# A change to a kernel

A Trainium2 kernel in Tile for eight cores. Each change is traced through the code before it is run; then its result is given, and at the end why.

## The inputs

From the reference program:

~~~python
kernel_name = 'mk_seq_postln_d1_jaxref_r4_d93ed7'
~~~

The reference program's inputs, by name, type and shape, before any split over the cores:

~~~text
L0_attn_x: bfloat16 [2, 2048, 256]
L0_attn_w_dw: bfloat16 [256, 3]
L0_attn_w_pw: bfloat16 [256, 256]
L0_attn_w_qkv: bfloat16 [768, 256]
L0_attn_w_o: bfloat16 [256, 256]
L0_attn_w_gate: bfloat16 [256, 256]
L0_attn_b_gate: bfloat16 [256]
L0_attn_ln_g: bfloat16 [256]
L0_attn_ln_b: bfloat16 [256]
L0_attn_w_moe_gate: bfloat16 [4, 256]
L0_attn_w1: bfloat16 [4, 1024, 256]
L0_attn_b1: bfloat16 [4, 1024]
L0_attn_w2: bfloat16 [4, 256, 1024]
L0_attn_b2: bfloat16 [4, 256]
L0_ffn_W_router: bfloat16 [256, 8]
L0_ffn_b_router: bfloat16 [8]
L0_ffn_W1: bfloat16 [8, 256, 1024]
L0_ffn_b1: bfloat16 [8, 1024]
L0_ffn_W2: bfloat16 [8, 1024, 256]
L0_ffn_b2: bfloat16 [8, 256]
~~~

## The kernel

This version passes the check below. Parts that the changes do not touch are left out, as marked.

~~~python
import numpy as np
import ml_dtypes
import concourse.bass as bass
from concourse import mybir
from concourse.libnrt import PhysicalAddress, logical_to_physical_core_id
from concourse.kernels.custom_comms.operand import get_peer_info
BF = mybir.dt.bfloat16
F32 = mybir.dt.float32
I32 = mybir.dt.int32
U32 = mybir.dt.uint32
ACT = mybir.ActivationFunctionType
ALU = mybir.AluOpType
AX = mybir.AxisListType
ENGT = mybir.EngineType
NOSYNC = mybir.DependencyInfo(mybir.DependencyClass.NoSync, mybir.DependencyReason.DATA)
ALL8 = [list(range(8))]
NPBF = ml_dtypes.bfloat16
T = 512
NB = 4
D = 256
HB = 2
HT = 256
def input_shard_spec():
    return {
        "L0_attn_w1": (("core_a", "core_b"), "hbm", None),
        "L0_attn_w2": (("core_a", "core_b"), None, "hbm"),
    }
def _tables():
# ... lines 29 to 35 left out
    cs = np.zeros((4, 128, 2, T), np.float32)
# ... lines 37 to 44 left out
    ident = np.eye(128)
    z = np.zeros((128, 128))
    rot = np.zeros((128, 128))
# ... lines 48 to 51 left out
    con1 = np.concatenate(
        [np.tile(causal, (1, 4)), np.tile((causal - 1) * 1e30, (1, 4)), bd, bd], axis=1
# ... lines 54 to 65 left out
    even = ((d // 16) % 2 == 0).astype(np.float32)
    conf = np.concatenate([ident, np.arange(8)[None, :].repeat(128, 0)], axis=1).astype(np.float32)
    pc = np.zeros((8, 128, 12), np.float32)
# ... lines 69 to 76 left out
def _peer(arm, q):
    ph = logical_to_physical_core_id(arm.logical - arm.logical % 8 + q, arm.node_id_4)
    return PhysicalAddress.from_phys(ph, node_id=arm.node_id_4)
def _engines(src, dst):
    return bin(get_peer_info(src, dst).peer_dma_mask).count("1")
def kernel(tc, ins, outs):
    from contextlib import ExitStack
    with ExitStack() as es:
        _body(tc, ins, outs, es)
def _body(tc, ins, outs, es):
    from contextlib import ExitStack
    nc = tc.nc
    V, S, G, PE = nc.vector, nc.scalar, nc.gpsimd, nc.tensor
# ... lines 90 to 98 left out
    ps = es.enter_context(tc.psum_pool(name="ps", bufs=1))
    def ct(shape, dt, name, tag=None):
        return cp.tile(shape, dt, name=name, tag=tag or name)
    def wt(shape, dt, name, tag=None, bufs=2):
        return wk.tile(shape, dt, name=name, tag=tag or name, bufs=bufs)
    def pmm(shape, dt=F32):
        return ps.tile(shape, dt, name="mm", tag="mm", bufs=3)
    turns = {"tr": 0, "acc": 0}
    def pone(name, i, shape, dt=F32):
        return ps.tile(shape, dt, name=name + str(i), tag=name + str(i), bufs=1)
    def ptr(shape, dt=BF):
        turns["tr"] ^= 1
        return pone("tr", turns["tr"], shape, dt)
    def pacc(shape, dt=F32):
        turns["acc"] ^= 1
        return pone("acc", turns["acc"], shape, dt)
    def pfa(shape, dt=F32):
        return ps.tile(shape, dt, name="fa", tag="fa", bufs=1)
    def behind(m, first):
        tc.add_manual_dep(m.ins, first.ins.name, NOSYNC, reason="first write of the bank")
# ... lines 119 to 121 left out
    nc.scalar.dma_start(out=idt[:], in_=id_d[:, :])
    x_tok = ct([128, NB, D], BF, "x_tok")
    nc.sync.dma_start(out=x_tok[:], in_=x[bass.ds(pid * T, T), :].rearrange("(b p) d -> p b d", p=128))
    wpn = ct([128, 2, D], BF, "wpn")
# ... lines 126 to 131 left out
    nc.scalar.dma_start(out=wqn[:], in_=ins["L0_attn_w_qkv"].rearrange("(b p) d -> p b d", p=128))
    pc = ct([128, 12], F32, "pc")
    nc.sync.dma_start(out=pc[:], in_=pc_d[bass.ds(pid * 128, 128), :])
    w1s = ct([128, 4, D], BF, "w1s")
    nc.sync.dma_start(out=w1s[:], in_=ins["L0_attn_w1"].rearrange("a (b p) d -> p (a b) d", p=128))
    cs = ct([128, 2, T], BF, "cs")
    nc.sync.dma_start(out=cs[:].rearrange("p a t -> p (a t)"), in_=cs_d[bass.ds((pid % 4) * 128, 128), :])
    w2s = ct([128, 2, 512], BF, "w2s")
    nc.sync.dma_start(out=w2s[:], in_=ins["L0_attn_w2"].rearrange("a (k p) f -> p (a k) f", p=128))
    con1 = ct([128, 1296], BF, "con1")
    nc.sync.dma_start(out=con1[:], in_=con1_d[:, :])
    won = ct([128, 2, D], BF, "won")
    nc.sync.dma_start(out=won[:], in_=ins["L0_attn_w_o"].rearrange("(b p) d -> p b d", p=128))
    wgn = ct([128, 2, D], BF, "wgn")
    nc.sync.dma_start(out=wgn[:], in_=ins["L0_attn_w_gate"].rearrange("(b p) d -> p b d", p=128))
    bg = ct([128, D], BF, "bg")
    G.memset(bg[:], 0.0)
# ... lines 149 to 169 left out
    nc.sync.dma_start(out=br_b[:], in_=ins["L0_ffn_b_router"].rearrange("(a d) -> a d", a=1).to_broadcast([128, 8]))
    ident = idt[:, 0:128]
    rot = idt[:, 128:256]
    cmask = con1[:, 0:512]
    negm = con1[:, 512:1024]
# ... lines 175 to 182 left out
    iota8 = conf[:, 128:136]
    hm0, hm1 = pc[:, 0:1], pc[:, 1:2]
    even, odd = pc[:, 2:3], pc[:, 3:4]
    rmask = pc[:, 4:12]
    zbf = ct([128, 512], BF, "zbf")
    V.memset(zbf[:], 0.0)
    nhalf = ct([128, 2], F32, "nhalf")
    V.memset(nhalf[:], -0.5)
    va = ct([128, NB, 16, 17], BF, "va")
    G.memset(va[:].rearrange("p b h m -> p (b h m)"), 1.0)
    manual = ExitStack()
    manual.enter_context(tc.manual_schedule(engines={ENGT.PE, ENGT.Activation, ENGT.DVE}))
    wdf = ct([128, 2, 3], F32, "wdf")
    wpd = ct([128, 3, 2, D], BF, "wpd")
    wqT = ct([128, 2, 768], BF, "wqT", "wqT")
    wrT = ct([128, 2, 512], BF, "wrT")
    xT = ct([128, 2, 515], BF, "xT", "xT")
    x1T = ct([128, 2, 513], BF, "x1T")
    wsh = ct([128, 2, 1024], BF, "wsh")
    W8a = ct([128, 8, 1024], BF, "W8a")
    W8b = ct([128, 8, 1024], BF, "W8b")
    qT = ct([128, 2, T], BF, "qT", "qT")
    kT = ct([128, 2, T], BF, "kT")
    kTm = ct([128, 2, 2, T], BF, "kTm", "kTm")
    kt = ct([128, NB, D], BF, "kt", "kt")
    snd = ct([128, 34], F32, "snd")
    rcv = ct([128, 8, 34], F32, "rcv")
    woT = ct([128, 2, D], BF, "woT")
    wgT = ct([128, 2, D], BF, "wgT")
    vc = ct([128, 128], F32, "vc")
    wmg = ct([128, 2, 4], BF, "wmg")
    wr = ct([128, 2, 8], F32, "wr")
    br = ct([128, 8], F32, "br")
    wheel = [0]
    def bank(shape, dt=F32):
        wheel[0] += 1
        return (pmm, pmm, pmm, ptr, ptr)[wheel[0] % 5](shape, dt)
    def keep(n):
        w = pfa([128, 512])
        for _ in range(n):
            PE.matmul(w[:], zbf[:, 0:128], zbf[:], start=True, stop=True)
    keep(10)
    V.tensor_copy(wdf[:], wdw[:])
    pw = [ptr([128, 2, 128]) for _ in range(2)]
    for k in range(2):
        for b in range(2):
            PE.transpose(pw[k][:, b, :], wpn[:, b, k * 128 : k * 128 + 128], ident)
    px = [pmm([128, NB, 128], BF) for _ in range(2)]
    for k in range(2):
        for b in range(NB):
            PE.transpose(px[k][:, b, :], x_tok[:, b, k * 128 : k * 128 + 128], ident)
    ph = pmm([128, 2, 4], BF)
    for k in range(2):
        PE.transpose(ph[:, k, 0:3], x_h[0:3, k * 128 : k * 128 + 128], ident[0:3, 0:3])
    for j in range(3):
        V.tensor_scalar(wpd[:, j, 0, :], pw[0][:].rearrange("p b t -> p (b t)"), wdf[:, 0, j : j + 1], None, ALU.mult)
        S.activation(wpd[:, j, 1, :], pw[1][:].rearrange("p b t -> p (b t)"), ACT.Copy, scale=wdf[:, 1, j : j + 1])
    V.tensor_copy(xT[:, 0, 3:515], px[0][:].rearrange("p b t -> p (b t)"))
    S.copy(xT[:, 1, 3:515], px[1][:].rearrange("p b t -> p (b t)"))
    V.tensor_scalar(xT[:, :, 0:3], ph[:, :, 0:3], hm0, None, ALU.mult)
    def qkw(which, mat, bank_):
        lo = which * 2
        tp = bank_([128, 2, 2, 128], F32)
        for k in range(2):
            for b in range(2):
                PE.matmul(tp[:, k, b, :], wqn[:, lo + b, k * 128 : k * 128 + 128], mat, start=True, stop=True)
        return tp
    def qkw_e(which, dst, tp, eng):
        lo = which * 2
        eng(dst[:, :, lo * 128 : lo * 128 + 256], tp[:].rearrange("p k b t -> p k (b t)"))
    keep(3)
    k0, k1 = qkw(1, ident, pacc), qkw(1, rot, pacc)
    qkw_e(1, wqT, k0, V.tensor_copy)
    qkw_e(1, wrT, k1, S.copy)
    keep(2)
    def share(i):
        tp = [ptr([128, 512]) for _ in range(2)]
        for h in range(2):
            for u in range(4):
                if i == 0:
                    src = w1s[:, u, h * 128 : h * 128 + 128]
                else:
                    fb, k = divmod(h * 4 + u, 2)
                    src = w2s[:, k, fb * 128 : fb * 128 + 128]
                PE.transpose(tp[h][:, u * 128 : u * 128 + 128], src, ident)
        return tp
    def share_e(i, tp):
        V.tensor_copy(wsh[:, i, 0:512], tp[0][:])
        S.copy(wsh[:, i, 512:1024], tp[1][:])
    def share_send(i):
        dst = (W8a, W8b)[i]
        with tc.collective(replica_groups=ALL8, shared_outs=[dst[:]], sems=1) as cc:
            inc = cc.remote_dma_broadcast_einops(dst[:], wsh[:, i, :], remote_sem=cc.sems[0], repeat="R p f -> S p R f")
            cc.wait_inc(cc.sems[0], inc, acquire=[dst[:]])
    def conv(c0, n, m):
        p_ = pmm([128, 257])
        for k in range(2):
            for j in range(3):
                PE.matmul(p_[:, 0:n], wpd[:, j, k, m * 128 : m * 128 + 128], xT[:, k, c0 + j : c0 + j + n], start=(k == 0 and j == 0), stop=False)
        PE.matmul(p_[:, 0:n], ident, xT[:, m, c0 + 2 : c0 + 2 + n], start=False, stop=True)
        (S.copy if m == 0 else V.tensor_copy)(x1T[:, m, c0 : c0 + n], p_[:, 0:n])
    conv(0, 257, 0)
    sh0 = share(0)
    share_e(0, sh0)
    share_send(0)
    conv(0, 257, 1)
    conv(257, 256, 0)
    conv(257, 256, 1)
    def proj(which, c, mat, bank_):
        off = which * 256 + c * 128
        p_ = bank_([128, T], F32)
        for k in range(2):
            PE.matmul(p_[:], mat[:, k, off : off + 128], x1T[:, k, 1:513], start=(k == 0), stop=(k == 1))
        return p_
    def rope(pp, dst, between):
        t0, t1, z, p1c, zp, ez = {}, {}, {}, {}, {}, {}
        for c in range(2):
            t0[c] = wt([128, T], BF, "rp0", None, 4)
            V.tensor_tensor(t0[c][:], pp[c, 0][:], cs[:, 0, :], ALU.mult)
            p1c[c] = wt([128, T], BF, "rp1", None, 3)
            S.copy(p1c[c][:], pp[c, 1][:])
        for c in range(2):
            t1[c] = wt([128, T], BF, "rpt")
            V.tensor_tensor(t1[c][:], p1c[c][:], cs[:, 1, :], ALU.mult)
            z[c] = wt([128, T], BF, "rpz")
            V.tensor_tensor(z[c][:], t0[c][:], t1[c][:], ALU.add)
        between()
        for c in range(2):
            zm = wt([128, T], BF, "rpm")
            V.tensor_scalar(zm[:], z[c][:], 0.0, None, ALU.min)
            zp[c] = wt([128, T], BF, "rpp")
            S.activation(zp[c][:], z[c][:], ACT.Relu)
            ez[c] = wt([128, T], BF, "rpe")
            S.activation(ez[c][:], zm[:], ACT.Exp)
        for c in range(2):
            V.tensor_tensor(dst[:, c, :], zp[c][:], ez[c][:], ALU.add)
    pk = {}
    pk[0, 0], pk[0, 1] = proj(1, 0, wqT, pmm), proj(1, 0, wrT, pmm)
    pk[1, 0], pk[1, 1] = proj(1, 1, wqT, pmm), proj(1, 1, wrT, pacc)
    v0 = qkw(2, ident, pacc)
    qkw_e(2, wqT, v0, S.copy)
    pv = []
    for h in range(2):
        p_ = ptr([128, 2, D], F32)
        for i in range(2):
            b = h * 2 + i
            for k in range(2):
                PE.matmul(p_[:, i, :], x1T[:, k, 1 + b * 128 : 129 + b * 128], wqT[:, k, 512:768], start=(k == 0), stop=(k == 1))
        pv.append(p_)
    rope(pk, kT, lambda: None)
    for h in range(2):
        S.copy(va[:, h * 2 : h * 2 + 2, :, 0:16], pv[h][:].rearrange("p b (h m) -> p b h m", m=16))
    q0, q1 = qkw(0, ident, pacc), qkw(0, rot, pacc)
    qkw_e(0, wqT, q0, V.tensor_copy)
    qkw_e(0, wrT, q1, S.copy)
    h1c = wt([128, 2], F32, "h1c")
    V.tensor_scalar(h1c[:], x1T[:, :, 0], hm0, None, ALU.mult)
    V.scalar_tensor_tensor(x1T[:, :, 0], x1T[:, :, 1], hm1, h1c[:], ALU.mult, ALU.add)
    for c in range(2):
        G.tensor_scalar(kTm[:, 0, c, :], kT[:, c, :], even, None, ALU.mult)
        G.tensor_scalar(kTm[:, 1, c, :], kT[:, c, :], odd, None, ALU.mult)
    tk = [ptr([128, 2, 2, 128]) for _ in range(2)]
    for h in range(2):
        for i in range(2):
            for c in range(2):
                PE.transpose(tk[h][:, i, c, :], kT[:, c, (h * 2 + i) * 128 : (h * 2 + i) * 128 + 128], ident)
    V.tensor_copy(kt[:, 0:2].rearrange("p b d -> p (b d)"), tk[0][:].rearrange("p b c t -> p (b c t)"))
    S.copy(kt[:, 2:4].rearrange("p b d -> p (b d)"), tk[1][:].rearrange("p b c t -> p (b c t)"))
    pq = {}
    pq[0, 0], pq[0, 1] = proj(0, 0, wqT, pmm), proj(0, 0, wrT, pmm)
    def state(n):
        p_ = pacc([128, 2, 136])
        for c in range(2):
            for b in range(n):
                PE.matmul(p_[:, c, :], kt[:, b, c * 128 : c * 128 + 128], va[:, b, c * 8 : c * 8 + 8, :].rearrange("p h m -> p (h m)"), start=(b == 0), stop=(b == n - 1))
        return p_
    p_ = state(NB)
    stm = wt([128, 272], F32, "stm", bufs=1)
    V.tensor_tensor(stm[:], p_[:].rearrange("p c f -> p (c f)"), bd2, ALU.mult)
    V.tensor_reduce(snd[:].rearrange("p (c m) -> p c m", c=2), stm[:].rearrange("p (c h m) -> p c m h", c=2, m=17), AX.X, ALU.add)
    with tc.collective(replica_groups=ALL8, shared_outs=[rcv[:]], sems=1) as cc:
        inc = cc.remote_dma_broadcast_einops(rcv[:], snd[:], remote_sem=cc.sems[0], repeat="R p f -> S p R f")
        cc.wait_inc(cc.sems[0], inc, acquire=[rcv[:]])
    pq[1, 0], pq[1, 1] = proj(0, 1, wqT, pmm), proj(0, 1, wrT, pacc)
    sl = ct([128, 3, 272], BF, "sl", "wqn")
    def prefix(j):
        p_ = state(j + 1)
        V.tensor_tensor(sl[:, j, :], p_[:].rearrange("p c f -> p (c f)"), bd2, ALU.mult)
    rope(pq, qT, lambda: None)
    sh1 = share(1)
    share_e(1, sh1)
    share_send(1)
    prefix(0)
    for src, dst, sc in ((wgn, wgT, 1.0), (won, woT, 0.5)):
        tp = ptr([128, 2, 2, 128])
        for k in range(2):
            for b in range(2):
                PE.transpose(tp[:, k, b, :], src[:, b, k * 128 : k * 128 + 128], ident)
        S.activation(dst[:].rearrange("p k e -> p (k e)"), tp[:].rearrange("p k b t -> p (k b t)"), ACT.Copy, scale=sc)
    dT = ct([128, 2, T], BF, "dT", "w1s")
    G.tensor_tensor(dT[:], x1T[:, :, 1:513], x1T[:, :, 0:512], ALU.subtract)
    gate = ct([128, NB, D], BF, "gate", "w2s")
    def gates_(h):
        p_ = pfa([128, 2, D])
        for i in range(2):
            b = h * 2 + i
            for k in range(2):
                PE.matmul(p_[:, i, :], dT[:, k, b * 128 : b * 128 + 128], wgT[:, k, :], start=(k == 0), stop=False)
            PE.matmul(p_[:, i, :], ones_r0, bg[:], start=False, stop=True)
        S.activation(gate[:, h * 2 : h * 2 + 2, :].rearrange("p b d -> p (b d)"), p_[:].rearrange("p b d -> p (b d)"), ACT.Tanh, scale=0.5)
    x2 = ct([128, NB, D], F32, "x2")
    tp = ptr([128, 128])
    PE.transpose(tp[:], vr[:], ident)
    S.copy(vc[:], tp[:])
    S.copy(wmg[:], tp[:, 116:124].rearrange("p (e k) -> p k e", k=2))
    G.tensor_copy(wr[:], wr_b[:])
    G.tensor_copy(br[:], br_b[:])
    hT = ct([128, 2, T], BF, "hT", "xT")
    gw = ct([128, NB, 4], F32, "gw")
    acc = ct([128, NB, D], F32, "acc")
    gwp = ct([128, NB, 128], BF, "gwp")
    G.memset(gwp[:].rearrange("p b e -> p (b e)"), 0.0)
    def rstd(mv, n):
        rs = wt([128, n], F32, "brs%d" % n)
        V.tensor_scalar(rs[:], mv, 1e-5, None, ALU.add)
        G.tensor_tensor(rs[:], rs[:], nhalf[:, 0:n], ALU.pow)
        return rs
    def stats(mv, src):
        st = wt([128, 6], F32, "bst")
        V.bn_stats(st[:], src)
        V.bn_aggr(mv, st[:])
    A = {}
    def hold(n):
        for _ in range(n):
            yield
    def blk(b):
        return slice(b * 128, b * 128 + 128)
    def scores(b, groups, bank, soft):
        bs = blk(b)
        if ("sT", b) not in A:
            A["sT", b] = wt([128, 4, 512], BF, "sT", "st4", 4)
        sT = A["sT", b]
        P_ = {i: bank([128, 4, 128], F32) for i in groups}
        for i in groups:
            if i in soft:
                PE.matmul(P_[i][:].rearrange("p a t -> p (a t)"), ident, negm, start=True, stop=False, skip_group_check=True)
        for i in groups:
            for c in range(2):
                for j in range(2):
                    PE.matmul(P_[i][:, c * 2 + j, :], kTm[32 * i : 32 * i + 32, j, c, bs], qT[32 * i : 32 * i + 32, c, bs], start=i not in soft, stop=True, skip_group_check=True)
        for i in groups:
            p_ = P_[i][:].rearrange("p a t -> p (a t)")
            if i in soft:
                S.activation(sT[:, i, :], p_, ACT.Relu)
            else:
                V.tensor_tensor(sT[:, i, :], p_, cmask, ALU.mult)
    sp = ct([128, 272], BF, "sp")
    def before():
        rw = wt([128, 8, 34], F32, "stm", bufs=1)
        V.tensor_tensor(rw[:], rcv[:], rmask.unsqueeze(2).to_broadcast([128, 8, 34]), ALU.mult)
        pre = wt([128, 34], F32, "pre")
        V.tensor_reduce(pre[:], rw[:].rearrange("p r m -> p m r"), AX.X, ALU.add)
        for c in range(2):
            V.tensor_tensor(
                sp[:, c * 136 : c * 136 + 136].rearrange("p (h m) -> p h m", m=17),
                bd2[:, 0:136].rearrange("p (h m) -> p h m", m=17),
                pre[:, c * 17 : c * 17 + 17].unsqueeze(1).to_broadcast([128, 8, 17]),
                ALU.mult,
            )
    w1f = ct([128, 16, 1024], BF, "w1f")
# ... lines 453 to 458 left out
    def values(b, bank):
        bs = blk(b)
        sT = A["sT", b]
        av = bank([128, 272], F32)
        first = PE.matmul(av[:], ident, zbf[:, 0:272], start=True, stop=False, skip_group_check=True)
        if b > 0:
            for c in range(2):
                PE.matmul(av[:, c * 136 : c * 136 + 136], qT[:, c, bs], sl[:, b - 1, c * 136 : c * 136 + 136], start=False, stop=False, skip_group_check=True)
        for i in range(4):
            for c in range(2):
                for j in range(2):
                    h = c * 8 + i * 2 + j
                    PE.matmul(av[:, h * 17 : h * 17 + 17], sT[:, i, (c * 2 + j) * 128 : (c * 2 + j) * 128 + 128], va[:, b, h, :], start=False, stop=False, skip_group_check=True)
        for c in range(2):
            PE.matmul(av[:, c * 136 : c * 136 + 136], qT[:, c, bs], sp[:, c * 136 : c * 136 + 136], start=False, stop=(c == 1), skip_group_check=True)
        A["av", b] = av
    def divide(b):
        avv = A["av", b][:].rearrange("p (h m) -> p h m", m=17)
        rd = wt([128, 16], F32, "rd")
        V.tensor_scalar(rd[:], avv[:, :, 16], 1e-6, None, ALU.add)
        V.reciprocal(rd[:], rd[:])
        at = wt([128, 16, 16], BF, "at")
        V.tensor_tensor(at[:], avv[:, :, 0:16], rd[:].unsqueeze(2).to_broadcast([128, 16, 16]), ALU.mult)
        A["at", b] = at
    def turn_at(b):
        at = A["at", b]
        tp = ptr([128, 2, 128])
        for k in range(2):
            PE.transpose(tp[:, k, :], at[:].rearrange("p h m -> p (h m)")[:, k * 128 : k * 128 + 128], ident)
        A["ap", b] = tp
    def turned_at(b, copy):
        aT = wt([128, 2, 128], BF, "aT")
        copy(aT[:], A["ap", b][:])
        A["aT", b] = aT
    def project(b, bank):
        aT = A["aT", b]
        po = bank([128, 2, D], F32)
        for k in range(2):
            PE.matmul(po[:, 1, k * 128 : k * 128 + 128], x1T[:, k, 1 + b * 128 : 129 + b * 128], ident, start=True, stop=True, skip_group_check=True)
        for k in range(2):
            PE.matmul(po[:, 0, :], aT[:, k, :], woT[:, k, :], start=(k == 0), stop=(k == 1), skip_group_check=True)
        A["po", b] = po
    def residual(hf, part):
        b0 = hf * HB
        if part == 0:
            A["go"] = [wt([128, D], F32, "go", "rpz") for _ in range(2)]
            A["mv", hf] = wt([128, 2, 2], F32, "bmv")
            A["st"] = [wt([128, 6], F32, "bst") for _ in range(2)]
        for i in range(2):
            b = b0 + i
            po, go, st = A["po", b], A["go"][i], A["st"][i]
            if part == 0:
                V.scalar_tensor_tensor(go[:], gate[:, b, :], 1.0, po[:, 0, :], ALU.add, ALU.mult)
            elif part == 1:
                V.tensor_tensor(x2[:, b, :], go[:], po[:, 1, :], ALU.add)
            elif part == 2:
                V.bn_stats(st[:], x2[:, b, :])
            else:
                V.bn_aggr(A["mv", hf][:, i, :], st[:])
    def scale(hf):
        mv = A["mv", hf]
        rs = rstd(mv[:, :, 1], 2)
        nb = wt([128, 2], F32, "nb")
        V.scalar_tensor_tensor(nb[:], mv[:, :, 0], -1.0, rs[:], ALU.mult, ALU.mult)
        A["rs", hf], A["nb", hf] = rs, nb
    def hidden(b, eng):
        hf, i = divmod(b, 2)
        rs, nb = A["rs", hf], A["nb", hf]
        xh = wt([128, D], BF, "xh")
        if eng is S:
            S.activation(xh[:], x2[:, b, :], ACT.Identity, bias=nb[:, i : i + 1], scale=rs[:, i : i + 1])
        else:
            V.tensor_scalar(xh[:], x2[:, b, :], rs[:, i : i + 1], nb[:, i : i + 1], ALU.mult, ALU.add)
        A["xh", b] = xh
    def hidden_t(b):
        xh = A["xh", b]
        tp = ptr([128, 2, 128])
        for k in range(2):
            PE.transpose(tp[:, k, :], xh[:, k * 128 : k * 128 + 128], ident)
        A["xp", b] = tp
    def hidden_e(b, eng):
        bs, tp = blk(b), A["xp", b]
        for k in range(2):
            if eng is S:
                S.activation(hT[:, k, bs], tp[:, k, :], ACT.Identity, bias=vc[:, 114 + k : 115 + k], scale=vc[:, 112 + k : 113 + k])
            else:
                V.tensor_scalar(hT[:, k, bs], tp[:, k, :], vc[:, 112 + k : 113 + k], vc[:, 114 + k : 115 + k], ALU.mult, ALU.add)
    def gating(hf):
        b0 = hf * HB
        bb = slice(b0, b0 + 2)
        lp = pfa([128, 2, 4], F32)
        for i in range(2):
            for k in range(2):
                PE.matmul(lp[:, i, :], hT[:, k, (b0 + i) * 128 : (b0 + i) * 128 + 128], wmg[:, k, :], start=(k == 0), stop=(k == 1))
        yield
        mx = wt([128, 2], F32, "mx")
        V.tensor_reduce(mx[:], lp[:], AX.X, ALU.max)
        lg = wt([128, 2, 4], F32, "lg")
        V.tensor_tensor(lg[:], lp[:], mx[:].unsqueeze(2).to_broadcast([128, 2, 4]), ALU.subtract)
        yield from hold(3)
        th = wt([128, 2, 4], F32, "th")
        S.activation(th[:], lg[:], ACT.Tanh, scale=0.5)
        yield from hold(2)
        de = wt([128, 2, 4], F32, "de")
        V.tensor_scalar(de[:], th[:], -1.0, 1.0, ALU.mult, ALU.add)
        V.reciprocal(de[:], de[:])
        ex = wt([128, 2, 4], F32, "ex")
        V.scalar_tensor_tensor(ex[:], th[:], 1.0, de[:], ALU.add, ALU.mult)
        yield
        sm = wt([128, 2], F32, "sm")
        V.tensor_reduce(sm[:], ex[:], AX.X, ALU.add)
        V.reciprocal(sm[:], sm[:])
        V.tensor_tensor(gw[:, bb, :], ex[:], sm[:].unsqueeze(2).to_broadcast([128, 2, 4]), ALU.mult)
        V.tensor_copy(gwp[:, bb, 0:4], gw[:, bb, :])
        yield from hold(8)
        tp = pfa([128, 2, 128], BF)
        for i in range(2):
            PE.transpose(tp[:, i, :], gwp[:, b0 + i, :], ident)
        yield
        gT = wt([128, 2, 128], BF, "gT")
        V.tensor_copy(gT[:], tp[:])
        yield from hold(4)
        p_ = pfa([128, 2, D])
        for i in range(2):
            PE.matmul(p_[:, i, :], gT[:, i, :], b2a[:], start=True, stop=False)
            PE.matmul(p_[:, i, :], ident, x_tok[:, b0 + i, :], start=False, stop=True)
        yield
        for i in range(2):
            V.tensor_tensor(acc[:, b0 + i, :], p_[:, i, :], x2[:, b0 + i, :], ALU.add)
            yield
    def tail():
        divide(2)
        yield
        scores(3, (0, 1), ptr, ())
        yield from hold(7)
        scores(3, (2, 3), ptr, ())
        yield from hold(7)
        values(3, ptr)
        turn_at(2)
        yield
        turned_at(2, V.tensor_copy)
        divide(3)
        yield from hold(5)
        turn_at(3)
        yield
        turned_at(3, V.tensor_copy)
        yield
        project(2, ptr)
        yield from hold(2)
        project(3, ptr)
        yield
        for part in range(4):
            residual(1, part)
            yield from hold(2)
        scale(1)
        yield from hold(10)
        hidden(2, V)
        hidden(3, V)
        yield from hold(4)
        hidden_t(2)
        yield
        hidden_e(2, V)
        yield
        hidden_t(3)
        yield
        hidden_e(3, V)
        yield from hold(4)
    H = {}
    def moe_up(m, c):
        hf, e = divmod(m, 4)
        t0 = hf * HT
        if c == 0:
            H[m] = wt([128, 8, HT], BF, "hid", "st4", 4)
        hid = H[m]
        p_ = pmm([128, 2, HT])
        for u in range(2):
            fb = c * 2 + u
            R, fi = 2 * e + fb // 4, fb % 4
            for k in range(2):
                PE.matmul(p_[:, u, :], W8a[:, R, k * 512 + fi * 128 : k * 512 + fi * 128 + 128], hT[:, k, t0 : t0 + HT], start=(k == 0), stop=(k == 1))
        for u in range(2):
            fb = c * 2 + u
            S.activation(hid[:, fb, :], p_[:, u, :], ACT.Silu, bias=vc[:, e * 8 + fb : e * 8 + fb + 1])
    def moe_down(m, c):
        hf, e = divmod(m, 4)
        if c == 0:
            H["y", m] = pacc([128, 2, D])
        hid, y = H[m], H["y", m]
        i = c // 2
# ... lines 648 to 654 left out
    def moe_acc(m, i):
        hf, e = divmod(m, 4)
        b = hf * HB + i
        V.scalar_tensor_tensor(acc[:, b, :], H["y", m][:, i, :], gw[:, b, e : e + 1], acc[:, b, :], ALU.mult, ALU.add)
    x3 = ct([128, NB, D], F32, "x3", "kTm")
    x3b = ct([128, NB, D], BF, "x3b", "qT")
    wgt = ct([128, NB, 8], F32, "wgt")
    mine = ct([128, NB, D], BF, "mine", "kt")
    ENG = {"P": (PE, ENGT.PE), "A": (S, ENGT.Activation), "V": (V, ENGT.DVE)}
    yTs = ct([128, 3, 2, HT], BF, "yTs", "wqT")
    G.memset(yTs[:].rearrange("p i a b -> p (i a b)"), 0.0)
    TW = ct([128, 2, 2, 8, 2], BF, "TW")
# ... lines 667 to 669 left out
    for key, (eng, _) in ENG.items():
# ... lines 671 to 676 left out
        regs[key] = (one, two, st)
    def normed(hf, dst, lag):
        b0 = hf * HB
        mv = wt([128, 2, 2], F32, "bmv2")
        for i in range(2):
            stats(mv[:, i, :], acc[:, b0 + i, :])
            yield
        rs = rstd(mv[:, :, 1], 2)
        yield from hold(3 + 4 * lag)
        for i in range(2):
            V.tensor_scalar(dst[:, b0 + i, :], acc[:, b0 + i, :], mv[:, i, 0:1], rs[:, i : i + 1], ALU.subtract, ALU.mult)
            yield
    def route(hf, q, bank):
# ... lines 690 to 705 left out
        yield from hold(1 + 2 * lag)
        x3Tf = wt([128, 2, 2, 128], F32, "x3Tf", "rpt")
        S.copy(x3Tf[:].rearrange("p a b c -> p (a b c)"), tpf[:].rearrange("p a b c -> p (a b c)"))
        yield from hold(2 + 2 * lag)
        lp = bank([128, 2, 8], F32)
# ... lines 711 to 741 left out
        M = wt([128, 2, 8], BF, "M")
# ... lines 743 to 781 left out
    def onehot(i, half=None):
        q, e = Q[i // 8], i % 8
        if half != 1:
            q["P", e] = wt([128, 2, HT], BF, "P", "rp0", 4)
        P = q["P", e]
        for tb in (0, 1) if half is None else (half,):
            V.tensor_scalar(P[:, tb, :], iota1, q["r1"][:, tb, e : e + 1], None, ALU.is_equal)
    def gather_x(i):
        q, e = Q[i // 8], i % 8
        n1 = q["sh"]["P"][e][0]
        b0, P = q["hf"] * HB, q["P", e]
        xp = pone("tr", 0, [128, 2, HT])
        for k in range(2):
            for tb in range(2):
                PE.matmul(xp[:, k, :].shape_from_register(n1), x3b[:, b0 + tb, k * 128 : k * 128 + 128], P[:, tb, :].shape_from_register(n1), start=(tb == 0), stop=(tb == 1))
        xe = wt([128, 2, HT], BF, "xe", "rp1", 3)
        n2 = q["sh"]["A"][e][1]
        S.activation(xe[:].shape_from_register(n2), xp[:].shape_from_register(n2), ACT.Copy)
        q["xe", e] = xe
    def gather_t(i):
        q, e = Q[i // 8], i % 8
        P = q["P", e]
        twp = pone("tr" if i == 0 else "acc", 1, [128, 2, 2])
        for sb in range(2):
            for tb in range(2):
                PE.matmul(twp[:, sb, :], P[:, tb, sb * 128 : sb * 128 + 128], TW[:, q["hf"], tb, e, :], start=(tb == 0), stop=(tb == 1))
        q["tw", e] = twp
    def slots(i):
        q, e = Q[i // 8], i % 8
        tw = wt([128, 2, 2], F32, "tw", None, 3)
        S.copy(tw[:], q["tw", e][:])
        q["tw", e] = tw
    def scatter(i):
        q, e = Q[i // 8], i % 8
        tw = q["tw", e]
        PT = wt([128, HT], BF, "PT", None, 4)
        V.tensor_scalar(PT[:], iota1, tw[:, 0, 0:1], tw[:, 0, 1:2], ALU.is_equal, ALU.mult)
        PT2 = wt([128, HT], BF, "PT2", None, 4)
        G.tensor_scalar(PT2[:], iota1, tw[:, 1, 0:1], tw[:, 1, 1:2], ALU.is_equal, ALU.mult)
        q["PT", e] = (PT, PT2)
    def up(i, c):
# ... lines 823 to 829 left out
        hid = q["hid", e]
        p_ = pmm([128, 2, HT])
        for u in range(2):
            fb = c * 2 + u
            for k in range(2):
                PE.matmul(p_[:, u, :].shape_from_register(n1["P"]), w1f[:, e * 2 + k, fb * 128 : fb * 128 + 128], xe[:, k, :].shape_from_register(n1["P"]), start=(k == 0), stop=(k == 1))
        for u in range(2):
            fb = c * 2 + u
            bias = vc[:, 32 + e * 8 + fb : 33 + e * 8 + fb]
            if c in on_act:
                S.activation(hid[:, fb, :].shape_from_register(n1["A"]), p_[:, u, :].shape_from_register(n1["A"]), ACT.Relu, bias=bias)
            else:
                V.tensor_scalar(hid[:, fb, :].shape_from_register(n1["V"]), p_[:, u, :].shape_from_register(n1["V"]), bias, 0.0, ALU.add, ALU.max)
    def down(i, c):
        q, e = Q[i // 8], i % 8
# ... lines 845 to 848 left out
        if c == 0:
            q["yp", e] = pone("acc", 0, [128, 2, HT])
        yp = q["yp", e]
        k = c // 2
# ... lines 853 to 857 left out
    def turn(i):
        q, e = Q[i // 8], i % 8
        n2 = q["sh"]["P"][e][1]
        yT = yTs[:, e % 3]
        ys = pone("tr", 1, [128, 2, 2, 128])
        for k in range(2):
            PE.matmul(ys[:, 0, k, :], yT[:, k, 0:128], ident, start=True, stop=True)
        for k in range(2):
            PE.matmul(ys[:, 1].shape_from_register(n2), yT[:, k, 128:256], id0[:, 128 - 128 * k : 384 - 128 * k].rearrange("p (a s) -> p a s", a=2).shape_from_register(n2), start=(k == 0), stop=(k == 1))
        q["ys", e] = ys
    def turned(i):
        q, e = Q[i // 8], i % 8
        n2 = q["sh"]["V"][e][1]
        ys = q["ys", e]
        yb = wt([128, 2, 2, 128], BF, "yb", "rpm", 2)
        S.copy(yb[:, 0], ys[:, 0])
        V.tensor_copy(yb[:, 1].shape_from_register(n2), ys[:, 1].shape_from_register(n2))
        q["yb", e] = yb
    def comb(i):
# ... lines 877 to 880 left out
        if e == 0:
            q["fa"] = pfa([128, 2, D])
            first = PE.matmul(q["fa"][:, 0, :], q["wT"][:, 0, :], b2f[:], start=True, stop=False, skip_group_check=True)
            behind(PE.matmul(q["fa"][:, 1, :], q["wT"][:, 1, :], b2f[:], start=False, stop=False, skip_group_check=True), first)
        fa = q["fa"]
        for tb in range(2):
            PE.matmul(fa[:, tb, :], PT[:, tb * 128 : tb * 128 + 128], yb[:, 0].rearrange("p a s -> p (a s)"), start=False, stop=False, skip_group_check=True)
            PE.matmul(fa[:, tb, :].rearrange("p (a s) -> p a s", a=2).shape_from_register(n2), PT2[:, tb * 128 : tb * 128 + 128], yb[:, 1].shape_from_register(n2), start=False, stop=(e == 7), skip_group_check=True)
    allo = W8a[:].rearrange("p r (b d) -> p r b d", b=NB)
    orow = outs[0].rearrange("b (r c p) d -> p (b r) c d", r=4, c=NB, p=128)
    def finish(q):
        hf, fa = q["hf"], q["fa"]
        b0 = hf * HB
        for tb in range(2):
            V.tensor_tensor(acc[:, b0 + tb, :], fa[:, tb, :], x3[:, b0 + tb, :], ALU.add)
            yield
        yield from normed(hf, mine, 1)
# ... lines 898 to 906 left out
                    cc.remote_dma(allo[:, r, bb], mine[:, bb], remote_sem=cc.sems[0], pid=me.peer_pid, routing_id=me.peer_routing_id, dma_engine_mask=me.peer_dma_mask)
                else:
                    cc.wait_entry_barrier(synchronizes=[allo[:, :, bb]])
                    cc.wait_inc(cc.sems[0], sum(_engines(_peer(arm, q_), arm.pa) for q_ in range(1, 8)), acquire=[allo[:, :, bb]])
        for c in range(b0, b0 + 2):
            nc.sync.dma_start(out=orow[:, :, c, :], in_=allo[:, :, c])
    Q = {0: {}, 1: {}}
    side, gates = [], []
    def slot(n=1):
        for _ in range(n):
            for line in (side, gates):
                if line and next(line[0], line) is line:
                    line.pop(0)
    def drain():
        while side or gates:
            slot()
    def at(f, i, *a):
        if 0 <= i < 16:
            f(i, *a)
    scores(0, (0, 1, 2, 3), bank, (1, 2, 3))
    before()
    scores(1, (0, 1, 2, 3), bank, (1, 2, 3))
    values(0, pacc)
    divide(0)
    prefix(1)
    values(1, pacc)
    divide(1)
    gates_(0)
    turn_at(0)
    turned_at(0, S.copy)
    turn_at(1)
    turned_at(1, S.copy)
    warm = wt([128, 1], F32, "warm")
    S.activation(warm[:], pc[:, 0:1], ACT.Silu)
    scores(2, (0, 1), ptr, (0, 1))
    project(0, pmm)
    project(1, pmm)
    for part in range(4):
        residual(0, part)
    gates_(1)
    scores(2, (2, 3), ptr, (2, 3))
    prefix(2)
    scale(0)
    hidden(0, V)
    hidden(1, V)
    keep(5)
    hidden_t(0)
    hidden_t(1)
    hidden_e(0, V)
    hidden_e(1, V)
    keep(3)
    values(2, pacc)
    turns["acc"] = 1
    gates.append(gating(0))
    side.append(tail())
    for m in range(-1, 8):
        if m == 3:
            while side:
                slot()
            gates.append(gating(1))
        if m == 4:
            side.append(route(0, Q[0], ptr))
        for c in range(4):
            if m + 1 < 8:
                moe_up(m + 1, c)
                slot(2 if m < 2 else 1)
            if m == 6 and c == 3:
                drain()
                onehot(0)
            if m == 7:
# ... lines 977 to 987 left out
            if m >= 0:
                moe_down(m, c)
                slot(2 if m < 2 or m == 3 else 1)
    up(0, 3)
    slots(0)
    onehot(2)
    side.append(route(1, Q[1], pmm))
    for i in range(0, 18):
        for c in range(4):
# ... lines 997 to 1023 left out
~~~

## The check

Each version is built for the chip and then run in the instruction-level simulator with its race detector on. The run must end, and the outputs must be finite and agree with the reference within bounds. A version can fail by a data race, a semaphore race, a deadlock, NaN or inf, wrong values, a read of memory that it has not written, or a refusal by the build. The simulator fills memory that was never written with NaN and refuses most reads of bytes that still belong to an earlier tile. Tile gives a tile its slot at its first write; tiles of one tag take their slots in the order in which the code first writes them, while other ready work may be reordered; a deadlock over slots is found when the kernel is built.

## Change 1, to the kernel above

~~~diff
--- before.py
+++ after.py
@@ -217,10 +217,12 @@
     def bank(shape, dt=F32):
         wheel[0] += 1
         return (pmm, pmm, pmm, ptr, ptr)[wheel[0] % 5](shape, dt)
-    def keep(n):
-        w = pfa([128, 512])
+    def keep(n, w=None):
+        w = w or pfa([128, 512])
         for _ in range(n):
             PE.matmul(w[:], zbf[:, 0:128], zbf[:], start=True, stop=True)
+    warm = wt([128, 1], F32, "warm")
+    S.activation(warm[:], nhalf[:, 0:1], ACT.Exp)
     keep(10)
     V.tensor_copy(wdf[:], wdw[:])
     pw = [ptr([128, 2, 128]) for _ in range(2)]
@@ -240,9 +242,8 @@
     V.tensor_copy(xT[:, 0, 3:515], px[0][:].rearrange("p b t -> p (b t)"))
     S.copy(xT[:, 1, 3:515], px[1][:].rearrange("p b t -> p (b t)"))
     V.tensor_scalar(xT[:, :, 0:3], ph[:, :, 0:3], hm0, None, ALU.mult)
-    def qkw(which, mat, bank_):
+    def qkw(which, mat, tp):
         lo = which * 2
-        tp = bank_([128, 2, 2, 128], F32)
         for k in range(2):
             for b in range(2):
                 PE.matmul(tp[:, k, b, :], wqn[:, lo + b, k * 128 : k * 128 + 128], mat, start=True, stop=True)
@@ -250,13 +251,16 @@
     def qkw_e(which, dst, tp, eng):
         lo = which * 2
         eng(dst[:, :, lo * 128 : lo * 128 + 256], tp[:].rearrange("p k b t -> p k (b t)"))
+    def sq(name, i):
+        return pone(name, i, [128, 2, 2, 128])
     keep(3)
-    k0, k1 = qkw(1, ident, pacc), qkw(1, rot, pacc)
+    k0 = qkw(1, ident, sq("acc", 0))
+    k1 = qkw(1, rot, sq("acc", 1))
     qkw_e(1, wqT, k0, V.tensor_copy)
     qkw_e(1, wrT, k1, S.copy)
-    keep(2)
-    def share(i):
-        tp = [ptr([128, 512]) for _ in range(2)]
+    v0 = qkw(2, ident, pfa([128, 2, 2, 128]))
+    qkw_e(2, wqT, v0, V.tensor_copy)
+    def share(i, tp):
         for h in range(2):
             for u in range(4):
                 if i == 0:
@@ -265,10 +269,6 @@
                     fb, k = divmod(h * 4 + u, 2)
                     src = w2s[:, k, fb * 128 : fb * 128 + 128]
                 PE.transpose(tp[h][:, u * 128 : u * 128 + 128], src, ident)
-        return tp
-    def share_e(i, tp):
-        V.tensor_copy(wsh[:, i, 0:512], tp[0][:])
-        S.copy(wsh[:, i, 512:1024], tp[1][:])
     def share_send(i):
         dst = (W8a, W8b)[i]
         with tc.collective(replica_groups=ALL8, shared_outs=[dst[:]], sems=1) as cc:
@@ -282,105 +282,119 @@
         PE.matmul(p_[:, 0:n], ident, xT[:, m, c0 + 2 : c0 + 2 + n], start=False, stop=True)
         (S.copy if m == 0 else V.tensor_copy)(x1T[:, m, c0 : c0 + n], p_[:, 0:n])
     conv(0, 257, 0)
-    sh0 = share(0)
-    share_e(0, sh0)
+    q0 = qkw(0, ident, sq("tr", 0))
+    q1 = qkw(0, rot, sq("tr", 1))
+    qkw_e(0, wqT, q0, V.tensor_copy)
+    qkw_e(0, wrT, q1, S.copy)
+    conv(0, 257, 1)
+    s0 = [pone("acc", h, [128, 512], BF) for h in range(2)]
+    share(0, s0)
+    V.tensor_copy(wsh[:, 0, 0:512], s0[0][:])
+    S.copy(wsh[:, 0, 512:1024], s0[1][:])
     share_send(0)
-    conv(0, 257, 1)
     conv(257, 256, 0)
     conv(257, 256, 1)
-    def proj(which, c, mat, bank_):
+    def proj(which, c, mat, p_):
         off = which * 256 + c * 128
-        p_ = bank_([128, T], F32)
         for k in range(2):
             PE.matmul(p_[:], mat[:, k, off : off + 128], x1T[:, k, 1:513], start=(k == 0), stop=(k == 1))
         return p_
-    def rope(pp, dst, between):
-        t0, t1, z, p1c, zp, ez = {}, {}, {}, {}, {}, {}
-        for c in range(2):
-            t0[c] = wt([128, T], BF, "rp0", None, 4)
-            V.tensor_tensor(t0[c][:], pp[c, 0][:], cs[:, 0, :], ALU.mult)
-            p1c[c] = wt([128, T], BF, "rp1", None, 3)
-            S.copy(p1c[c][:], pp[c, 1][:])
-        for c in range(2):
-            t1[c] = wt([128, T], BF, "rpt")
-            V.tensor_tensor(t1[c][:], p1c[c][:], cs[:, 1, :], ALU.mult)
-            z[c] = wt([128, T], BF, "rpz")
-            V.tensor_tensor(z[c][:], t0[c][:], t1[c][:], ALU.add)
-        between()
-        for c in range(2):
-            zm = wt([128, T], BF, "rpm")
-            V.tensor_scalar(zm[:], z[c][:], 0.0, None, ALU.min)
-            zp[c] = wt([128, T], BF, "rpp")
-            S.activation(zp[c][:], z[c][:], ACT.Relu)
-            ez[c] = wt([128, T], BF, "rpe")
-            S.activation(ez[c][:], zm[:], ACT.Exp)
-        for c in range(2):
-            V.tensor_tensor(dst[:, c, :], zp[c][:], ez[c][:], ALU.add)
-    pk = {}
-    pk[0, 0], pk[0, 1] = proj(1, 0, wqT, pmm), proj(1, 0, wrT, pmm)
-    pk[1, 0], pk[1, 1] = proj(1, 1, wqT, pmm), proj(1, 1, wrT, pacc)
-    v0 = qkw(2, ident, pacc)
-    qkw_e(2, wqT, v0, S.copy)
+    def rope_t0(R, c):
+        R["t0", c] = wt([128, T], BF, "rp0", None, 4)
+        V.tensor_tensor(R["t0", c][:], R["p", c, 0][:], cs[:, 0, :], ALU.mult)
+    def rope_p1(R, c):
+        R["p1", c] = wt([128, T], BF, "rp1", None, 3)
+        S.copy(R["p1", c][:], R["p", c, 1][:])
+    def rope_z(R, c):
+        t1 = wt([128, T], BF, "rpt")
+        V.tensor_tensor(t1[:], R["p1", c][:], cs[:, 1, :], ALU.mult)
+        z = R["z", c] = wt([128, T], BF, "rpz")
+        V.tensor_tensor(z[:], R["t0", c][:], t1[:], ALU.add)
+        zm = wt([128, T], BF, "rpm")
+        V.tensor_scalar(zm[:], z[:], 0.0, None, ALU.min)
+        R["e", c] = wt([128, T], BF, "rpe")
+        S.activation(R["e", c][:], zm[:], ACT.Exp)
+    def rope_phi(R, c, dst):
+        V.scalar_tensor_tensor(dst[:, c, :], R["z", c][:], 0.0, R["e", c][:], ALU.max, ALU.add)
+    K_, Q_ = {}, {}
+    K_["p", 0, 0] = proj(1, 0, wqT, pmm([128, T]))
+    K_["p", 0, 1] = proj(1, 0, wrT, pmm([128, T]))
+    K_["p", 1, 0] = proj(1, 1, wqT, pmm([128, T]))
+    K_["p", 1, 1] = proj(1, 1, wrT, pone("acc", 1, [128, T]))
     pv = []
     for h in range(2):
-        p_ = ptr([128, 2, D], F32)
+        p_ = pone("tr", h, [128, 2, D])
         for i in range(2):
             b = h * 2 + i
             for k in range(2):
                 PE.matmul(p_[:, i, :], x1T[:, k, 1 + b * 128 : 129 + b * 128], wqT[:, k, 512:768], start=(k == 0), stop=(k == 1))
         pv.append(p_)
-    rope(pk, kT, lambda: None)
-    for h in range(2):
-        S.copy(va[:, h * 2 : h * 2 + 2, :, 0:16], pv[h][:].rearrange("p b (h m) -> p b h m", m=16))
-    q0, q1 = qkw(0, ident, pacc), qkw(0, rot, pacc)
-    qkw_e(0, wqT, q0, V.tensor_copy)
-    qkw_e(0, wrT, q1, S.copy)
+    for c in range(2):
+        rope_t0(K_, c)
+        rope_p1(K_, c)
+    Q_["p", 0, 0] = proj(0, 0, wqT, pmm([128, T]))
+    Q_["p", 0, 1] = proj(0, 0, wrT, pmm([128, T]))
+    Q_["p", 1, 0] = proj(0, 1, wqT, pmm([128, T]))
+    Q_["p", 1, 1] = proj(0, 1, wrT, pone("acc", 0, [128, T]))
+    s1 = [pfa([128, 512], BF), pone("acc", 1, [128, 512], BF)]
+    share(1, s1)
+    for c in range(2):
+        rope_z(K_, c)
+        S.copy(va[:, c * 2 : c * 2 + 2, :, 0:16], pv[c][:].rearrange("p b (h m) -> p b h m", m=16))
     h1c = wt([128, 2], F32, "h1c")
     V.tensor_scalar(h1c[:], x1T[:, :, 0], hm0, None, ALU.mult)
     V.scalar_tensor_tensor(x1T[:, :, 0], x1T[:, :, 1], hm1, h1c[:], ALU.mult, ALU.add)
-    for c in range(2):
-        G.tensor_scalar(kTm[:, 0, c, :], kT[:, c, :], even, None, ALU.mult)
-        G.tensor_scalar(kTm[:, 1, c, :], kT[:, c, :], odd, None, ALU.mult)
-    tk = [ptr([128, 2, 2, 128]) for _ in range(2)]
+    dT = ct([128, 2, T], BF, "dT", "w1s")
+    G.tensor_tensor(dT[:], x1T[:, :, 1:513], x1T[:, :, 0:512], ALU.subtract)
+    rope_phi(K_, 0, kT)
+    rope_t0(Q_, 0)
+    rope_phi(K_, 1, kT)
+    keep(4, pone("tr", 0, [128, 512]))
+    tk = [pone("tr", h, [128, 2, 2, 128], BF) for h in range(2)]
     for h in range(2):
         for i in range(2):
             for c in range(2):
                 PE.transpose(tk[h][:, i, c, :], kT[:, c, (h * 2 + i) * 128 : (h * 2 + i) * 128 + 128], ident)
     V.tensor_copy(kt[:, 0:2].rearrange("p b d -> p (b d)"), tk[0][:].rearrange("p b c t -> p (b c t)"))
     S.copy(kt[:, 2:4].rearrange("p b d -> p (b d)"), tk[1][:].rearrange("p b c t -> p (b c t)"))
-    pq = {}
-    pq[0, 0], pq[0, 1] = proj(0, 0, wqT, pmm), proj(0, 0, wrT, pmm)
-    def state(n):
-        p_ = pacc([128, 2, 136])
+    def state(n, p_):
         for c in range(2):
             for b in range(n):
                 PE.matmul(p_[:, c, :], kt[:, b, c * 128 : c * 128 + 128], va[:, b, c * 8 : c * 8 + 8, :].rearrange("p h m -> p (h m)"), start=(b == 0), stop=(b == n - 1))
         return p_
-    p_ = state(NB)
+    rope_p1(Q_, 0)
+    rope_t0(Q_, 1)
+    rope_p1(Q_, 1)
+    S.copy(wsh[:, 1, 0:512], s1[0][:])
+    S.copy(wsh[:, 1, 512:1024], s1[1][:])
+    p_ = state(NB, pone("tr", 0, [128, 2, 136]))
     stm = wt([128, 272], F32, "stm", bufs=1)
     V.tensor_tensor(stm[:], p_[:].rearrange("p c f -> p (c f)"), bd2, ALU.mult)
     V.tensor_reduce(snd[:].rearrange("p (c m) -> p c m", c=2), stm[:].rearrange("p (c h m) -> p c m h", c=2, m=17), AX.X, ALU.add)
     with tc.collective(replica_groups=ALL8, shared_outs=[rcv[:]], sems=1) as cc:
         inc = cc.remote_dma_broadcast_einops(rcv[:], snd[:], remote_sem=cc.sems[0], repeat="R p f -> S p R f")
         cc.wait_inc(cc.sems[0], inc, acquire=[rcv[:]])
-    pq[1, 0], pq[1, 1] = proj(0, 1, wqT, pmm), proj(0, 1, wrT, pacc)
+    share_send(1)
     sl = ct([128, 3, 272], BF, "sl", "wqn")
-    def prefix(j):
-        p_ = state(j + 1)
+    def prefix(j, p_):
+        state(j + 1, p_)
         V.tensor_tensor(sl[:, j, :], p_[:].rearrange("p c f -> p (c f)"), bd2, ALU.mult)
-    rope(pq, qT, lambda: None)
-    sh1 = share(1)
-    share_e(1, sh1)
-    share_send(1)
-    prefix(0)
-    for src, dst, sc in ((wgn, wgT, 1.0), (won, woT, 0.5)):
-        tp = ptr([128, 2, 2, 128])
+    wT = [pone("tr", 1, [128, 2, 2, 128], BF), pone("acc", 1, [128, 2, 2, 128], BF)]
+    for src, tp in ((wgn, wT[0]), (won, wT[1])):
         for k in range(2):
             for b in range(2):
                 PE.transpose(tp[:, k, b, :], src[:, b, k * 128 : k * 128 + 128], ident)
+    for c in range(2):
+        G.tensor_scalar(kTm[:, 1, c, :], kT[:, c, :], odd, None, ALU.mult)
+    rope_z(Q_, 0)
+    rope_z(Q_, 1)
+    V.tensor_scalar(kTm[:, 0, 0, :], kT[:, 0, :], even, None, ALU.mult)
+    rope_phi(Q_, 0, qT)
+    V.tensor_scalar(kTm[:, 0, 1, :], kT[:, 1, :], even, None, ALU.mult)
+    rope_phi(Q_, 1, qT)
+    for tp, dst, sc in ((wT[0], wgT, 1.0), (wT[1], woT, 0.5)):
         S.activation(dst[:].rearrange("p k e -> p (k e)"), tp[:].rearrange("p k b t -> p (k b t)"), ACT.Copy, scale=sc)
-    dT = ct([128, 2, T], BF, "dT", "w1s")
-    G.tensor_tensor(dT[:], x1T[:, :, 1:513], x1T[:, :, 0:512], ALU.subtract)
+    keep(8)
     gate = ct([128, NB, D], BF, "gate", "w2s")
     def gates_(h):
         p_ = pfa([128, 2, D])
@@ -391,7 +405,7 @@
             PE.matmul(p_[:, i, :], ones_r0, bg[:], start=False, stop=True)
         S.activation(gate[:, h * 2 : h * 2 + 2, :].rearrange("p b d -> p (b d)"), p_[:].rearrange("p b d -> p (b d)"), ACT.Tanh, scale=0.5)
     x2 = ct([128, NB, D], F32, "x2")
-    tp = ptr([128, 128])
+    tp = pone("tr", 1, [128, 128], BF)
     PE.transpose(tp[:], vr[:], ident)
     S.copy(vc[:], tp[:])
     S.copy(wmg[:], tp[:, 116:124].rearrange("p (e k) -> p k e", k=2))
@@ -588,6 +602,7 @@
             yield
     def tail():
         divide(2)
+        prefix(2, pfa([128, 2, 136]))
         yield
         scores(3, (0, 1), ptr, ())
         yield from hold(7)
@@ -928,27 +943,26 @@
     scores(1, (0, 1, 2, 3), bank, (1, 2, 3))
     values(0, pacc)
     divide(0)
-    prefix(1)
+    prefix(0, pone("acc", turns["acc"] ^ 1, [128, 2, 136]))
     values(1, pacc)
     divide(1)
-    gates_(0)
     turn_at(0)
     turned_at(0, S.copy)
+    gates_(0)
     turn_at(1)
     turned_at(1, S.copy)
-    warm = wt([128, 1], F32, "warm")
-    S.activation(warm[:], pc[:, 0:1], ACT.Silu)
-    scores(2, (0, 1), ptr, (0, 1))
     project(0, pmm)
     project(1, pmm)
+    S.activation(warm[:], pc[:, 0:1], ACT.Silu)
     for part in range(4):
         residual(0, part)
-    gates_(1)
-    scores(2, (2, 3), ptr, (2, 3))
-    prefix(2)
+    scores(2, (0, 1), ptr, (0, 1))
     scale(0)
     hidden(0, V)
     hidden(1, V)
+    gates_(1)
+    scores(2, (2, 3), ptr, (2, 3))
+    prefix(1, pacc([128, 2, 136]))
     keep(5)
     hidden_t(0)
     hidden_t(1)
~~~

### Trace

**1. The hunks, in order.**
- `keep` takes an optional tile. `warm` is created earlier and written by an Exp of `nhalf`.
- `qkw` takes a tile. The K weights go to acc0/acc1 and V's to fa, evacuated by VectorE into `wqT` columns 512:768.
- `share` takes its tiles, and `share_e` goes.
- Q weights go to tr0/tr1 between the convs; share 0 goes to acc0/acc1.
- `rope` is split into `rope_t0`, `rope_p1`, `rope_z` and `rope_phi`. Tag `rpp` goes.
- Q projections and share 1 (fa, acc1) move ahead of K's features. `dT` moves up.
- `keep(4, …)` uses tr0; `tk` uses tr0/tr1 and `state` tr0. `share_send(1)` directly follows the `rcv` collective.
- `wT` uses tr1/acc1, and half of `kTm` moves to VectorE. `keep(8)` is added and the `vr` transpose uses tr1.
- `prefix(0)`, `prefix(1)` and `prefix(2)` move later, the last into `tail` on fa. Gates, scores and warm are reordered.

**2. Do the early PSUM tags cycle without a wait that points forward?** PE, Activation and DVE are in `manual_schedule`, so a tile that waits for a reader placed behind the waiter could deadlock.
- `pw` takes tr1 then tr0 (`turns["tr"]` goes 1, 0) and is read by the `wpd` lines.
- q0 in tr0 and q1 in tr1 come after those readers. `pv` in tr0/tr1 follows the two `qkw_e(0, …)` lines.
- acc0: k0, then s0[0], then Q's (1,1). acc1: k1, then s0[1], K's (1,1), then s1[1]. Each earlier tile has its evacuation written before the next tile's first matmul; for s1[1] it is `rope_p1(K_, 1)`.
- fa: keep(10), keep(3), v0, s1[0]. v0 is read by `qkw_e(2, wqT, v0, V.tensor_copy)` well before.
- mm: px, px, ph, four convs, then three K and three Q tiles. The Q tiles reuse slots read by `rope_t0(K_, 0)`, `rope_p1(K_, 0)` and `rope_t0(K_, 1)`, all earlier in the code.

No forward wait appears up to here.

**3. Does the K/Q interleave lock the three in-order queues?**
- ScalarE: p1 K0, p1 K1, Exp K0, va half 0, Exp K1, va half 1, kt half, p1 Q0, p1 Q1, two wsh copies, Exp Q0, Exp Q1, wgT, woT, vc, wmg.
- VectorE: t0 K0, t0 K1, z K0, z K1, halo, phi K0, t0 Q0, phi K1, kt half, t0 Q1, stm, the snd reduce, z Q0, z Q1, with even masks and phi Q.
- PE: K, pv, Q, share 1, keep(4), tk, state, wT.

keep(4) waits for the first va copy, which needs Exp K0 and `pv`; neither needs later PE work. tk waits for both phi K, which need only Exp K. `t0 Q0` stands ahead of phi K1, but its Q projection precedes share 1 on PE. The state matmuls need both kt halves and va, and both kt copies precede p1 Q0 and t0 Q1. wT in acc1 waits for the second wsh copy, behind p1 Q1, whose source is already projected. There is no cycle.

**4. SBUF tags.** `rp0` has four slots for K0, K1, Q0, Q1. `rp1` has three: the fourth tile, p1 Q1, waits for p1 K0, last read in `rope_z(K_, 0)`, which precedes it. `rpz` and `rpe` have two: Q0's tiles wait for `rope_phi(K_, 0, kT)`, earlier on VectorE. `rpm` waits for Exp K. Later `go` on `rpz` waits for phi Q. `dT` on tag `w1s` waits for share 0, and `gate` on `w2s` for share 1, both earlier. `sl` on `wqn` waits for the last Q weight matmul. Removing `rpp` only frees space, so no sum is needed.

**5. Is the new feature formula the same?** `V.scalar_tensor_tensor(dst[:, c, :], R["z", c][:], 0.0, R["e", c][:], ALU.max, ALU.add)` gives max(z,0)+exp(min(z,0)). The old code added Relu(z) and the same Exp. The values agree, and both tensors are in SBUF at the same start partition. The masks `kTm[:, 0, c]` use `even` and `kTm[:, 1, c]` use `odd`, as before. VectorE takes a [P,1] scalar pointer, as the Trainium skill's Vector page allows.

**6. Halo column.** `x1T[:, :, 0]` is rewritten by VectorE after all convs. Projections and pv read columns 1:513. `dT` reads 0:512 and is issued after the rewrite, so Tile sees the dependency. This question closes with the code order.

**7. Could `prefix` come too late for `values`?** `values(b)` reads `sl[:, b - 1]`. `prefix(0, …)` is before `values(1, pacc)`. `prefix(1, pacc(...))` is before `values(2, pacc)`. `prefix(2, …)` runs in the first tail step, before `values(3, ptr)`. All three slices have writers before their readers. `kt` is overwritten only by `mine` in `finish`, far later.

**8. acc and tr parity in the attention part.** `turns` enters with acc 0, tr 0.
- values(0) gets acc1, after woT's evacuation of wT[1]. prefix(0) gets `turns["acc"] ^ 1` = acc0, last read by `rope_p1(Q_, 1)`.
- values(1) gets acc0, after prefix(0)'s multiply on VectorE. prefix(1) gets acc1, after `divide(0)`. values(2) gets acc0, after `divide(1)`.
- `turns["acc"] = 1` makes the first `moe_down` tile acc0, released by `divide(2)` in the first slot during m = -1.
- scores(0) takes mm, mm, tr1, tr0; scores(1) takes mm three times and tr1; turn_at(0) tr0, turn_at(1) tr1; scores(2) tr0, tr1 twice; hidden_t tr0, tr1. Every predecessor is evacuated earlier in code.

The two projections hold two of three mm slots until `residual`; nothing between them asks for mm.

**9. Does the flipped tr parity hurt later explicit `pone("tr", …)`?** The tail alternates: values(3) tr0, turn_at(2) tr1, turn_at(3) tr0 after `divide(3)`, project(2) tr1, project(3) tr0. `drain()` finishes `route(0, …)` before the gathers, and `route(1, …)` uses pmm. Part of route is left out, so its own tiles cannot be listed, but the printed alternation shows only a mirror image.

**10. fa near the tail.** Order: keep(8) after the wsh copy, gates 0, gates 1, keep(5), keep(3), prefix(2), then gating(0). In the first `slot`, `side` precedes `gates`, so prefix(2)'s multiply on VectorE is traced before gating's matmul into fa. It is one bank with a complete write and read. `state` runs its two groups in turn, so the second group's bit clear cannot damage unfinished sums, as the PSUM page of the Trainium skill describes.

**11. New reads and collectives.** The warm Exp reads `nhalf`, memset to -0.5 earlier. keep(4)'s tile is written and never read. `share_send(1)` follows both wsh copies, and the order share 0, rcv, share 1 is kept on every core. Each collective has its own `sems`.

**12. Weighing.** No fault was found. The riskiest new access is prefix(2)'s fa tile within the generators; `side` being stepped before `gates` closes it, and `values(3, ptr)` comes later. Remaining doubt lies in unprinted route lines and the tile truth test in `w or pfa(...)`. The forecast is a pass.

Verdict before the run: it passes the check (chance of passing: 87 in 100).

### Result

The version passed the check.

## Why change 1 passed

A near version deadlocked:

~~~text
concourse.bass_interp.DeadlockException: Deadlock detected!
Tile fa_392 (needed by I-393, InstMatmult from kernel.py::223) is waiting for a slot of tag 'fa' (without tag= or offset=, a tile's tag is its name) of pool 'ps' (bufs=1); all of that tag's slots are held by fa_355.
If the tiles on a line above must be live at the same time, raise bufs= for their tag or give some of them another tag.
Core 0, ins I-394, InstMatmult from kernel.py::223 deadlocked waiting for instruction I-393, InstMatmult from kernel.py::223 to start in instruction I-394
[cut]
~~~

From that version to this one:

~~~diff
--- before.py
+++ after.py
@@ -218,6 +218,6 @@
         wheel[0] += 1
         return (pmm, pmm, pmm, ptr, ptr)[wheel[0] % 5](shape, dt)
-    def keep(n):
-        w = pfa([128, 512])
+    def keep(n, w=None):
+        w = w or pfa([128, 512])
         for _ in range(n):
             PE.matmul(w[:], zbf[:, 0:128], zbf[:], start=True, stop=True)
@@ -350,5 +350,5 @@
     rope_t0(Q_, 0)
     rope_phi(K_, 1, kT)
-    keep(4)
+    keep(4, pone("tr", 0, [128, 512]))
     tk = [pone("tr", h, [128, 2, 2, 128], BF) for h in range(2)]
     for h in range(2):
~~~

The easiest place to break was `keep(4, pone("tr", 0, [128, 512]))`, written between `share(1, s1)` and the `tk` transposes. PE, Activation and DVE run in the written order, by `manual_schedule`. The keep tile can be written only once its slot's previous tile is released.

In slot tr0 that tile is `pv[0]`. Its reader is the first `va` copy, written on ScalarE before `rope_phi(K_, 0, kT)`, and it needs no later PE work. So the wait points backward.

The near version had `keep(4)`, which takes `pfa`. Tag `fa` has `bufs=1`, and `s1 = [pfa([128, 512], BF), ...]` still held it. Its reader `S.copy(wsh[:, 1, 0:512], s1[0][:])` stands on ScalarE behind the `kt` copy, which reads `tk[1]`, whose transposes stand on PE behind the keep matmuls. The keep waits for that copy, and that copy waits for the keep.

The message fits: `fa_392`, needed by I-393, waits for tag 'fa', held by `fa_355`. The message does not name the Python tile, but line 223 is the matmul in `keep`, only this keep call changed in the version that passed, and the `fa` tile written just before it is `s1[0]`. The deciding rule comes from code and message: in fixed queue order, the write that waits for a one-slot tag must not stand ahead of work that the holder's last reader needs.

On a chip. No chip run of this version is shown, and a pass in the simulator leaves that open.

The trace in hindsight. The forecast was right. 

Step 3 decided it: "keep(4) waits for the first va copy, which needs Exp K0 and `pv`; neither needs later PE work". Recounted on the three queues, that holds. Step 2's fa list, ending at `s1[0]`, is right, but the trace did not ask what `fa` would have done at that keep, and step 12 ranked prefix(2)'s fa tile as riskiest although the near run broke at the keep.

Step 9 rested in part on the left-out lines of `route`. The pass settles that doubt for the simulator, and with it the doubt about `w or pfa(...)`.

To carry over. When filler matmuls are placed under a fixed schedule, name the last reader of the tile that holds their one-slot PSUM tag. Check that this reader does not stand, on its own queue, behind an instruction that needs PE work written after the filler.
